# A change to a kernel

A Trainium2 kernel in raw Bass. Each change is traced through the code before it is run; then its result is given, and at the end why.

## The inputs

From the reference program:

~~~python
kernel_name = 'mk_adj_resnorm_d2_adj_r2_e39ee8'
~~~

The reference program's inputs, by name, type and shape:

~~~text
x: float32 [4096, 128]
adj: float32 [4096, 4096]
L0_gnn_d_list: float32 [3, 4096]
L0_gnn_weight: float32 [128, 128]
L0_gnn_filt: float32 [3, 4096]
L0_gnn_bias: float32 [128]
L1_gnn_W_in: float32 [128, 128]
L1_gnn_W_out: float32 [128, 128]
~~~

## The kernel

This version passes the check below.

~~~python
from contextlib import ExitStack
import concourse.bass as bass
from concourse import mybir
F32 = mybir.dt.float32
F32R = mybir.dt.float32r
BF16 = mybir.dt.bfloat16
ALU = mybir.AluOpType
ACT = mybir.ActivationFunctionType
AX_X = mybir.AxisListType.X
P = 128
TPB = 4
BLK = P * TPB
HALF = BLK // 2
RING = 6
EPS = 1e-5
WARM = 6
def graph_kernel(nc, xT_b, x_t, adj_b, adjT_b, coef_t, W0, bias, W_in, W_out, ident_d, out):
    NB = adj_b.shape[0]
    NT = NB * TPB
    KD = coef_t.shape[2]
    ROWS4 = [3, 4, 2, 5, 1, 6, 0, 7]
    phase1 = [((I + 1 + k) % NB, I) for I in range(NB) for k in range(NB)]
    phase2 = [(J, I) for I in range(NB - 2, -1, -1) for J in range(NB - 1, I, -1)]
    phase3 = [(I, J) for J in range(NB) for I in range(NB - 1, -1, -1)]
    phase4 = [(J, I) for I in ROWS4 for J in range(I + 1)]
    N1 = len(phase1)
    N2 = N1 + len(phase2)
    N3 = N2 + len(phase3)
    N4 = N3 + len(phase4)
    chunks = phase1 + phase2 + phase3 + phase4
    HELD = [N1 - 4, N1 - 3, N1 - 2]
    last2 = {I: N1 + k for k, (J, I) in enumerate(phase2) if J == I + 1}
    last4 = [n for n in range(N3, N4) if chunks[n][0] == chunks[n][1]]
    y_behind = {N1 + 3: [N1]}
    for n in range(N1 + 4, N2):
        done = sum(len(m) for m in y_behind.values())
        many = 2 if n == N1 + 6 else 1
        y_behind[n] = list(range(N1 + done, N1 + done + many))
    y_rest = list(range(N1 + sum(len(m) for m in y_behind.values()), N2))
    turn1 = {NB * I + NB + 1: I for I in range(NB - 1)}
    diag1 = {NB * I + NB + 3: I for I in range(NB - 1)}
    rank = {}
    def ranked(n):
        rank[n] = len(rank) + 1
    for n in range(N1):
        if chunks[n][0] != chunks[n][1] and n not in HELD:
            ranked(n)
        if n in diag1:
            ranked(NB * diag1[n] + NB - 1)
    for n in HELD + [N1 - 1]:
        ranked(n)
    for n in range(N1, N2):
        for m in y_behind.get(n, []):
            ranked(m)
    for n in y_rest + list(range(N2, N4)):
        ranked(n)
    NAT_Z, NAT_O, NAT_H, NAT_Y = NB, 2 * NB, 3 * NB, 4 * NB
    with ExitStack() as ctx:
        def sb(name, shape, dt=F32):
            return ctx.enter_context(nc.sbuf_tensor(name, shape, dt))
        def pb(name, banks):
            return ctx.enter_context(nc.psum_tensor(name, [P, banks, BLK], F32))
        def sem(name):
            return ctx.enter_context(nc.semaphore(name))
        CHUNK = 4 * TPB * BLK
        ring_at = nc.sbuf_top // 64 * 64 - 2 * RING * CHUNK
        raw, lo, hi = [], [], []
        for r in range(RING):
            at = ring_at + 2 * r * CHUNK
            raw.append(nc.alloc_sbuf_tensor_at(f"raw{r}", [P, TPB, BLK], F32, offset=at))
            lo.append(nc.alloc_sbuf_tensor_at(f"lo{r}", [P, TPB, BLK], F32R, offset=at))
            hi.append(nc.alloc_sbuf_tensor_at(f"hi{r}", [P, TPB, BLK], F32R, offset=at + CHUNK))
        x_hi = sb("x_hi", [P, NT, P], F32R)
        x_lo = sb("x_lo", [P, NT, P], F32R)
        v_hi = sb("v_hi", [P, NT, P], F32R)
        v_lo = sb("v_lo", [P, NT, P], F32R)
        rows = sb("rows", [P, NT, P])
        part = sb("part", [P, NB - 1, BLK])
        turned = sb("turned", [P, 2, BLK])
        w0 = sb("w0", [P, P])
        w_in = sb("w_in", [P, P])
        w_out = sb("w_out", [P, P])
        ident = sb("ident", [P, P])
        bias_b = sb("bias_b", [P, P])
        coef = sb("coef", [P, 2, KD, NT])
        ctmp = sb("ctmp", [P, KD, NT])
        scale = sb("scale", [P, NT])
        sums = sb("sums", [P, NT, NB])
        deg = sb("deg", [P, 2, NT])
        dtmp = sb("dtmp", [P, 3, NT])
        eps = sb("eps", [P, 1])
        stats = sb("stats", [P, TPB, 6])
        mv = sb("mv", [P, 2, TPB, 2])
        std = sb("std", [P, 2, TPB])
        rstd = sb("rstd", [P, 2, TPB])
        newt = sb("newt", [P, TPB])
        shift = sb("shift", [P, 2, TPB])
        warm = sb("warm", [P, BLK], BF16)
        assert nc.sbuf_base <= ring_at
        accA = pb("accA", 2)
        accB = pb("accB", 2)
        nat = pb("nat", 2)
        accC = pb("accC", 2)
        acc4 = [accA[:, 0], accA[:, 1], accC[:, 0], accC[:, 1]]
        s_w0 = sem("w0_loaded")
        s_xT = [sem(f"xT_loaded{b}") for b in range(NB)]
        s_x = sem("x_loaded")
        s_small = sem("small_loaded")
        s_piece = [sem(f"first_chunk_loaded{t}") for t in range(TPB)]
        s_raw = [sem(f"raw_loaded{r}") for r in range(RING)]
        s_st = sem("out_stored")
        s_warm = sem("warm_ready")
        s_xhi = sem("x_hi_ready")
        s_hi0 = sem("first_hi_ready")
        s_hi = sem("hi_ready")
        s_tz = sem("turned_by_act")
        s_ys = sem("y_part_saved")
        s_std = sem("deviation_ready")
        s_lp = sem("last_part_saved")
        s_out = sem("out_ready")
        s_xlo = sem("x_lo_ready")
        s_lo0 = sem("first_lo_ready")
        s_lo = sem("lo_ready")
        s_v = sem("v_ready")
        s_os = sem("o_taken")
        s_ty = sem("turned_y_ready")
        s_nat = sem("nat_read")
        s_x1 = sem("x1_ready")
        s_var = sem("variance_ready")
        s_rs = sem("scale_shift_ready")
        s_dve = sem("dve_step")
        s_rel = sem("chunks_released")
        s_z1 = sem("z_done")
        s_o = sem("o_done")
        s_n = sem("nat_filled")
        s_h = sem("last_half_done")
        small = [(ident[:], ident_d), (coef[:], coef_t),
                 (bias_b[:], bias.rearrange("(a f) -> a f", a=1).broadcast_to([P, P])),
                 (w_out[:], W_out), (w_in[:], W_in)]
        block = ctx.enter_context(nc.Block())
        def block_of(I):
            return slice(TPB * I, TPB * I + TPB)
        def loads(n):
            return 16 * (n // RING + (1 if n % RING else 0))
        @block.sync
        def _(sp):
            def load(n):
                if n >= RING:
                    sp.wait_ge(s_rel, rank[n - RING])
                a, b = chunks[n]
                src = adj_b if N2 <= n < N3 else adjT_b
                sp.dma_start(raw[n % RING][:], src[a, b]).then_inc(s_raw[n % RING], 16)
            def store(r, tiles):
                I = ROWS4[r]
                lo_t, hi_t = TPB * I + tiles[0], TPB * I + tiles[-1] + 1
                sp.dma_start(out[P * lo_t:P * hi_t, :].rearrange("(t p) f -> p t f", p=P),
                             rows[:, lo_t:hi_t, :]).then_inc(s_st, 16)
            J, I = chunks[0]
            for t in range(TPB):
                sp.dma_start(raw[0][:, t], adjT_b[J, I, :, t]).then_inc(s_piece[t], 16)
            for n in range(1, N4):
                if n < NB:
                    b = chunks[n][0]
                    sp.dma_start(rows[:, block_of(b)].rearrange("p t f -> p (t f)"), xT_b[b]).then_inc(s_xT[b], 16)
                load(n)
                if n == NB - 1:
                    for dst, s in small:
                        sp.dma_start(dst, s).then_inc(s_small, 16)
                if 2 * NB <= n < 3 * NB:
                    b = n - 2 * NB
                    sp.wait_ge(s_xlo, NB)
                    sp.dma_start(rows[:, block_of(b)], x_t[:, block_of(b)]).then_inc(s_x, 16)
                if n - 14 in last4:
                    r = last4.index(n - 14)
                    sp.wait_ge(s_out, r + 1)
                    store(r, range(TPB))
            for r in range(NB - 1):
                if last4[r] + 14 >= N4:
                    sp.wait_ge(s_out, r + 1)
                    store(r, range(TPB))
            for h in range(2):
                sp.wait_ge(s_out, NB + h)
                store(NB - 1, range(2 * h, 2 * h + 2))
            sp.wait_ge(s_st, 16 * (NB + 1))
        @block.scalar
        def _(act):
            def split(n):
                slot = n % RING
                K, C = chunks[n]
                if n:
                    act.wait_ge(s_raw[slot], loads(n))
                if n < N1 or N2 <= n < N3:
                    for t in range(TPB):
                        if n == 0:
                            act.wait_ge(s_piece[t], 16)
                        last = nc.scalar.activation(hi[slot][:, t], raw[slot][:, t], ACT.Copy,
                                                    accum_out=sums[:, TPB * K + t, C:C + 1])
                        if n == 0:
                            last.then_inc(s_hi0, 1)
                else:
                    last = nc.scalar.activation(hi[slot][:], raw[slot][:], ACT.Copy)
                if n:
                    last.then_inc(s_hi, 1)
            def x_parts(n):
                b = chunks[n][0]
                act.wait_ge(s_n, n + 1)
                nc.scalar.activation(x_hi[:, block_of(b)], nat[:, n % 2].rearrange("p (t f) -> p t f", t=TPB),
                                     ACT.Copy).then_inc(s_xhi, 1)
            def turn_z(I):
                act.wait_ge(s_z1, I + 1)
                if I >= 2:
                    act.wait_ge(s_n, NAT_Z + I - 1)
                nc.scalar.activation(turned[:, I % 2], accA[:, I % 2], ACT.Copy).then_inc(s_tz, 1)
            def turn_h(J):
                act.wait_ge(s_rel, rank[N2 + NB * J + NB - 1])
                act.wait_ge(s_n, NAT_H + J - 1)
                nc.scalar.activation(turned[:, J % 2], accB[:, J % 2], ACT.Copy).then_inc(s_tz, 1)
            def save_y(I):
                act.wait_ge(s_rel, rank[last2[I]])
                act.wait_ge(s_os, 2 * NB - 1 - I)
                nc.scalar.activation(part[:, I], accA[:, I % 2], ACT.Copy).then_inc(s_ys, 1)
            def deviation(k, at):
                act.wait_ge(s_var, k + 1)
                nc.scalar.activation(std[:, k % 2, at], mv[:, k % 2, at, 1], ACT.Sqrt,
                                     bias=eps[:, 0:1]).then_inc(s_std, 1)
            def put_out(k, r, tiles):
                act.wait_ge(s_rs, k - NB + 1)
                for t in tiles:
                    row = TPB * ROWS4[r] + t
                    last = nc.scalar.activation(rows[:, row], rows[:, row], ACT.Identity,
                                                bias=shift[:, k % 2, t:t + 1], scale=rstd[:, k % 2, t:t + 1])
                last.then_inc(s_out, 1)
            act.dma_start(w0[:], W0).then_inc(s_w0, 16)
            b = chunks[0][0]
            act.dma_start(rows[:, block_of(b)].rearrange("p t f -> p (t f)"), xT_b[b]).then_inc(s_xT[b], 16)
            def row_end(n, behind):
                return (n - behind - (NB - 1)) // NB if (n - behind) % NB == NB - 1 else -1
            for n in range(N4):
                if n < NB:
                    x_parts(n)
                split(n)
                I = row_end(n, 2)
                if 0 <= I < NB - 1 and n < N1 + 2:
                    turn_z(I)
                if n == N1 + 1:
                    turn_z(NB - 1)
                for I in range(NB - 1, -1, -1):
                    if n == (N1 + 4 if I == NB - 1 else last2[I] + (5 if I == NB - 2 else 4)):
                        deviation(NB - 1 - I, slice(0, TPB))
                for I in range(NB - 2, -1, -1):
                    if n == last2[I] + 5:
                        save_y(I)
                J = row_end(n - N2, 3)
                if n >= N2 and 0 <= J < NB:
                    turn_h(J)
                for r in range(NB - 1):
                    if n == last4[r] + 7:
                        put_out(NB + r, r, range(TPB))
                    if n == last4[r] + 6:
                        deviation(NB + r, slice(0, TPB))
            act.wait_ge(s_rel, rank[N4 - 2])
            act.wait_ge(s_ty, NB - 1)
            nc.scalar.activation(part[:, NB - 2], acc4[(NB - 1) % 4], ACT.Copy).then_inc(s_lp, 1)
            for h in range(2):
                deviation(2 * NB - 1 + h, slice(2 * h, 2 * h + 2))
                put_out(2 * NB - 1 + h, NB - 1, range(2 * h, 2 * h + 2))
        @block.vector
        def _(dve):
            steps = [0]
            def then(ins):
                steps[0] += 1
                ins.then_inc(s_dve, 1)
                dve.wait_ge(s_dve, steps[0])
            def low(n):
                slot = n % RING
                if n == 0:
                    for t in range(TPB):
                        dve.wait_ge(s_hi0, t + 1)
                        nc.vector.tensor_tensor(lo[slot][:, t], raw[slot][:, t], hi[slot][:, t],
                                                ALU.subtract).then_inc(s_lo0, 1)
                    return
                dve.wait_ge(s_hi, n)
                nc.vector.tensor_tensor(lo[slot][:], raw[slot][:], hi[slot][:], ALU.subtract).then_inc(s_lo, 1)
            def x_parts(n):
                b = chunks[n][0]
                dve.wait_ge(s_xhi, n + 1)
                nc.vector.tensor_tensor(x_lo[:, block_of(b)], nat[:, n % 2].rearrange("p (t f) -> p t f", t=TPB),
                                        x_hi[:, block_of(b)], ALU.subtract).then_inc(s_xlo, 1)
            def inverse(k):
                then(nc.vector.tensor_reduce(dtmp[:, 0], sums[:], AX_X, ALU.add))
                then(nc.vector.tensor_scalar(dtmp[:, 1], dtmp[:, 0], 0.0, None, ALU.is_gt))
                then(nc.vector.tensor_tensor(dtmp[:, 2], dtmp[:, 0], dtmp[:, 1], ALU.mult))
                then(nc.vector.tensor_scalar(dtmp[:, 1], dtmp[:, 1], -1.0, 1.0, ALU.mult, ALU.add))
                then(nc.vector.tensor_tensor(dtmp[:, 0], dtmp[:, 1], dtmp[:, 2], ALU.add))
                then(nc.vector.reciprocal(deg[:, k], dtmp[:, 0]))
            def scales():
                dve.wait_ge(s_small, 16 * len(small))
                then(nc.vector.tensor_tensor(ctmp[:], coef[:, 0], coef[:, 1], ALU.mult))
                then(nc.vector.tensor_tensor(ctmp[:], ctmp[:], coef[:, 0], ALU.mult))
                then(nc.vector.tensor_tensor(scale[:], ctmp[:, 0], ctmp[:, 1], ALU.add))
                for k in range(2, KD):
                    then(nc.vector.tensor_tensor(scale[:], scale[:], ctmp[:, k], ALU.add))
            def biased(b):
                dve.wait_ge(s_x, 16 * NB)
                for t in range(TPB * b, TPB * b + TPB):
                    last = nc.vector.tensor_tensor(rows[:, t], rows[:, t], bias_b[:], ALU.add)
                then(last)
            def v_block(I):
                dve.wait_ge(s_n, NAT_Z + I + 1)
                v = turned[:, I % 2].rearrange("p (t f) -> p t f", t=TPB)
                for t in range(TPB):
                    last = nc.vector.tensor_scalar(v[:, t], nat[:, I % 2, P * t:P * t + P],
                                                   scale[:, TPB * I + t:TPB * I + t + 1], None, ALU.mult)
                last.then_inc(s_nat, 1)
                dve.wait_ge(s_nat, I + 1)
                then(nc.vector.tensor_copy(v_hi[:, block_of(I)], v))
                nc.vector.tensor_tensor(v_lo[:, block_of(I)], v, v_hi[:, block_of(I)],
                                        ALU.subtract).then_inc(s_v, 1)
            def o_part(I):
                dve.wait_ge(s_rel, rank[NB * I + NB - 1])
                nc.vector.tensor_copy(part[:, I], accB[:, I % 2]).then_inc(s_os, 1)
            def o_sum(I):
                u = 2 * NB - 1 - I
                dve.wait_ge(s_n, NB + u - 1)
                if I == NB - 1:
                    dve.wait_ge(s_v, NB)
                    dve.wait_ge(s_rel, rank[N1 - 1])
                    nc.vector.tensor_copy(turned[:, u % 2], accB[:, I % 2]).then_inc(s_os, 1)
                    return
                dve.wait_ge(s_o, NB - 1 - I)
                dve.wait_ge(s_os, u - 1)
                nc.vector.tensor_tensor(turned[:, u % 2], accB[:, I % 2], part[:, I], ALU.add).then_inc(s_os, 1)
            def moments(k, I, tiles):
                for t in tiles:
                    last = nc.vector.bn_stats(stats[:, t], rows[:, TPB * I + t])
                then(last)
                for t in tiles:
                    last = nc.vector.bn_aggr(mv[:, k % 2, t], stats[:, t])
                last.then_inc(s_var, 1)
            def inverse_std(k, at):
                dve.wait_ge(s_std, k + 1)
                r, var, q = rstd[:, k % 2, at], mv[:, k % 2, at, 1], newt[:, at]
                then(nc.vector.reciprocal(r, std[:, k % 2, at]))
                then(nc.vector.scalar_tensor_tensor(q, var, EPS, r, ALU.add, ALU.mult))
                then(nc.vector.scalar_tensor_tensor(q, q, -0.5, r, ALU.mult, ALU.mult))
                then(nc.vector.scalar_tensor_tensor(r, q, 1.5, r, ALU.add, ALU.mult))
            def x1_block(I):
                k = NB - 1 - I
                dve.wait_ge(s_n, NAT_O + k + 1)
                nc.vector.tensor_tensor(rows[:, block_of(I)], nat[:, k % 2].rearrange("p (t f) -> p t f", t=TPB),
                                        rows[:, block_of(I)], ALU.add).then_inc(s_nat, 1)
                dve.wait_ge(s_nat, NB + k + 1)
                moments(k, I, range(TPB))
            def x1_parts(I):
                k = NB - 1 - I
                inverse_std(k, slice(0, TPB))
                for t in range(TPB):
                    last = nc.vector.tensor_scalar(rows[:, TPB * I + t], rows[:, TPB * I + t], mv[:, k % 2, t, 0:1],
                                                   rstd[:, k % 2, t:t + 1], ALU.subtract, ALU.mult)
                then(last)
                then(nc.vector.tensor_copy(x_hi[:, block_of(I)], rows[:, block_of(I)]))
                nc.vector.tensor_tensor(x_lo[:, block_of(I)], rows[:, block_of(I)], x_hi[:, block_of(I)],
                                        ALU.subtract).then_inc(s_x1, 1)
            def h_block(J):
                dve.wait_ge(s_n, NAT_H + J + 1)
                dve.wait_ge(s_x1, NB)
                for t in range(TPB * J, TPB * J + TPB):
                    last = nc.vector.scalar_tensor_tensor(rows[:, t], nat[:, J % 2, P * (t % TPB):P * (t % TPB) + P],
                                                          deg[:, 0, t:t + 1], rows[:, t], ALU.mult, ALU.add)
                last.then_inc(s_nat, 1)
            def y_sum(r):
                I = ROWS4[r]
                dve.wait_ge(s_rel, rank[last4[r]])
                dve.wait_ge(s_n, NAT_Y + r - 1)
                nc.vector.tensor_tensor(turned[:, r % 2], acc4[r % 4], part[:, I], ALU.add).then_inc(s_ty, 1)
            def out_block(k, r, tiles, e):
                I = ROWS4[r]
                dve.wait_ge(s_n, e + 1)
                dve.wait_ge(s_nat, e - NB)
                if k >= NB + 2:
                    dve.wait_ge(s_out, k - NB - 1)
                for t in tiles:
                    row = TPB * I + t
                    last = nc.vector.scalar_tensor_tensor(rows[:, row], nat[:, e % 2, P * t:P * t + P],
                                                          deg[:, 1, row:row + 1], rows[:, row], ALU.mult, ALU.add)
                last.then_inc(s_nat, 1)
                dve.wait_ge(s_nat, e - NB + 1)
                moments(k, I, tiles)
            def out_scale(k, at):
                inverse_std(k, at)
                nc.vector.scalar_tensor_tensor(shift[:, k % 2, at], mv[:, k % 2, at, 0], -1.0, rstd[:, k % 2, at],
                                               ALU.mult, ALU.mult).then_inc(s_rs, 1)
            nc.vector.memset(warm[:], 0.0).then_inc(s_warm, 1)
            then(nc.vector.memset(eps[:], EPS))
            for n in range(N4):
                if n < NB:
                    x_parts(n)
                low(n)
                if n == NB:
                    scales()
                for I in range(NB - 1):
                    if n == NB * I + NB + 3:
                        v_block(I)
                    if n == NB * I + NB + 6:
                        o_part(I)
                if n >= 30 and (n - 30) % 3 == 0 and (n - 30) // 3 < NB:
                    biased((n - 30) // 3)
                if n == N1 + 1:
                    v_block(NB - 1)
                if n == N1 + 2:
                    o_sum(NB - 1)
                if n == N1 + 3:
                    x1_block(NB - 1)
                    x1_parts(NB - 1)
                    o_sum(NB - 2)
                if n == N1 + 4:
                    x1_block(NB - 2)
                if n == N1 + 5:
                    x1_parts(NB - 2)
                for I in range(NB - 3, -1, -1):
                    if n == last2[I] + (3 if I == NB - 3 else 2):
                        o_sum(I)
                    if n == last2[I] + 4:
                        x1_block(I)
                        x1_parts(I)
                if n == N1 + 8:
                    inverse(0)
                for J in range(NB):
                    if n == N2 + NB * J + NB - 1 + 5:
                        h_block(J)
                if n == N3 + 1:
                    inverse(1)
                for r in range(NB - 1):
                    if n == last4[r] + 6:
                        out_scale(NB + r, slice(0, TPB))
                    if n == last4[r] + 5:
                        out_block(NB + r, r, range(TPB), NAT_Y + r)
                    if n == last4[r] + 3:
                        y_sum(r)
            r = NB - 1
            for h in range(2):
                at = slice(HALF * h, HALF * h + HALF)
                dve.wait_ge(s_lp, 1)
                dve.wait_ge(s_h, h + 1)
                dve.wait_ge(s_n, NAT_Y + r - 1)
                nc.vector.tensor_tensor(turned[:, r % 2, at], accB[:, h, at], part[:, NB - 2, at],
                                        ALU.add).then_inc(s_ty, 1)
                if h == 1:
                    out_block(NB + r, r, range(2), NAT_Y + r)
                    out_scale(NB + r, slice(0, 2))
            out_block(NB + r + 1, r, range(2, TPB), NAT_Y + r + 1)
            out_scale(NB + r + 1, slice(2, TPB))
        @block.tensor
        def _(pe):
            def product(acc, r_hi, r_lo, K, n, first, last):
                h, l = hi[n % RING], lo[n % RING]
                if n:
                    pe.wait_ge(s_hi, n)
                for t in range(TPB):
                    if n == 0:
                        pe.wait_ge(s_hi0, t + 1)
                    nc.tensor.matmul(acc, r_hi[:, TPB * K + t], h[:, t], start=(first and t == 0), stop=False)
                    nc.tensor.matmul(acc, r_lo[:, TPB * K + t], h[:, t], start=False, stop=False)
                if n:
                    pe.wait_ge(s_lo, n)
                for t in range(TPB):
                    if n == 0:
                        pe.wait_ge(s_lo0, t + 1)
                    mm = nc.tensor.matmul(acc, r_hi[:, TPB * K + t], l[:, t], start=False,
                                          stop=(last and t == TPB - 1))
                return mm
            def room(e):
                if 2 <= e < NB + 2:
                    pe.wait_ge(s_xlo, e - 1)
                elif e >= NB + 2:
                    pe.wait_ge(s_nat, e - NB - 1)
            def by_rows(e, u, w, tiles):
                room(e)
                for t in tiles:
                    to = slice(P * t, P * t + P)
                    mm = nc.tensor.matmul(nat[:, e % 2, to], turned[:, u % 2, to], w[:], start=True, stop=True)
                mm.then_inc(s_n, 1)
            def transposes(e, u):
                room(e)
                for t in range(TPB):
                    to = slice(P * t, P * t + P)
                    mm = nc.tensor.transpose(nat[:, e % 2, to], turned[:, u % 2, to], ident[:])
                mm.then_inc(s_n, 1)
            def x_w0(n):
                b = chunks[n][0]
                pe.wait_ge(s_xT[b], 16)
                if n == 0:
                    pe.wait_ge(s_w0, 16)
                room(n)
                for t in range(TPB):
                    mm = nc.tensor.matmul(nat[:, n % 2, P * t:P * t + P], rows[:, TPB * b + t], w0[:],
                                          start=True, stop=True)
                mm.then_inc(s_n, 1)
            def turn_z(I):
                pe.wait_ge(s_tz, I + 1)
                if I == 0:
                    pe.wait_ge(s_small, 16 * len(small))
                transposes(NAT_Z + I, I)
            def turn_o(I):
                pe.wait_ge(s_os, 2 * NB - 1 - I)
                transposes(NAT_O + NB - 1 - I, 2 * NB - 1 - I)
            def o_product(n, first, last):
                J, I = chunks[n]
                pe.wait_ge(s_v, J + 1)
                return product(accB[:, I % 2], v_hi, v_lo, J, n, first, last)
            def o_first(n):
                J, I = chunks[n]
                if J == 0 and I >= 2:
                    pe.wait_ge(s_os, I - 1)
                return o_product(n, J == 0, J == I)
            def y_product(n):
                J, I = chunks[n]
                pe.wait_ge(s_x1, NB - J)
                if J == NB - 1:
                    pe.wait_ge(s_tz, NB)
                    if I <= NB - 4:
                        pe.wait_ge(s_ys, NB - 3 - I)
                product(accA[:, I % 2], x_hi, x_lo, J, n, J == NB - 1, J == I + 1).then_inc(s_rel, 1)
            pe.wait_ge(s_warm, 1)
            for _ in range(WARM):
                nc.tensor.matmul(accC[:, 0], warm[:, 0:P], warm[:], start=True, stop=True)
            x_w0(0)
            for n in range(N1):
                J, I = chunks[n]
                if n < NB:
                    if n + 1 < NB:
                        x_w0(n + 1)
                    pe.wait_ge(s_xlo, n + 1)
                if n % NB == 0 and I >= 2:
                    pe.wait_ge(s_tz, I - 1)
                mm = product(accA[:, I % 2], x_hi, x_lo, J, n, n % NB == 0, J == I)
                if J == I:
                    mm.then_inc(s_z1, 1)
                elif J > I:
                    mm.then_inc(s_rel, 1)
                elif n not in HELD:
                    o_first(n).then_inc(s_rel, 1)
                if n in turn1:
                    turn_z(turn1[n])
                if n in diag1:
                    o_first(NB * diag1[n] + NB - 1).then_inc(s_rel, 1)
            o_first(HELD[0]).then_inc(s_rel, 1)
            turn_z(NB - 1)
            o_first(HELD[1]).then_inc(s_rel, 1)
            o_first(HELD[2]).then_inc(s_rel, 1)
            o_first(N1 - 1).then_inc(s_rel, 1)
            for n in range(N1, N2):
                J, I = chunks[n]
                if J == NB - 1:
                    pe.wait_ge(s_os, 2 * NB - 3 - I)
                mm = o_product(n, J == NB - 1, J == I + 1)
                if J == I + 1:
                    mm.then_inc(s_o, 1)
                if n == N1:
                    turn_o(NB - 1)
                for m in y_behind.get(n, []):
                    y_product(m)
                if n == N1 + 3:
                    turn_o(NB - 2)
                for I in range(NB - 3, 0, -1):
                    if n == last2[I] + (3 if I == NB - 3 else 2):
                        turn_o(I)
            for m in y_rest[:-1]:
                y_product(m)
            turn_o(0)
            y_product(y_rest[-1])
            for n in range(N2, N3):
                I, J = chunks[n]
                pe.wait_ge(s_x1, NB - I)
                if n % NB == N2 % NB:
                    if J < 2:
                        pe.wait_ge(s_os, 2 * NB - 1 - J)
                    else:
                        pe.wait_ge(s_tz, NB + J - 1)
                product(accB[:, J % 2], x_hi, x_lo, I, n, I == NB - 1, I == 0).then_inc(s_rel, 1)
                if n >= N2 + NB and (n - N2) % NB == 2:
                    pe.wait_ge(s_tz, NB + J)
                    by_rows(NAT_H + J - 1, J - 1, w_out, range(TPB))
            r = 0
            for n in range(N3, N4 - 1):
                J, I = chunks[n]
                if J == 0:
                    if r < 2:
                        pe.wait_ge(s_ys, NB - 1)
                    elif r >= 4:
                        pe.wait_ge(s_ty, r - 3)
                mm = product(acc4[r % 4], x_hi, x_lo, J, n, J == 0, J == I or n == N4 - 2)
                mm.then_inc(s_rel, 1)
                if J == I:
                    r += 1
                if n == N3 + 2:
                    pe.wait_ge(s_tz, 2 * NB)
                    by_rows(NAT_H + NB - 1, NB - 1, w_out, range(TPB))
                for q in range(NB - 1):
                    if n == last4[q] + 2:
                        pe.wait_ge(s_ty, q + 1)
                        by_rows(NAT_Y + q, q, w_in, range(TPB))
            n, r = N4 - 1, NB - 1
            J, I = chunks[n]
            h, l = hi[n % RING], lo[n % RING]
            pe.wait_ge(s_tz, 2 * NB)
            pe.wait_ge(s_hi, n)
            pe.wait_ge(s_lo, n)
            for s in range(2):
                at = slice(HALF * s, HALF * s + HALF)
                for t in range(TPB):
                    nc.tensor.matmul(accB[:, s, at], x_hi[:, TPB * J + t], h[:, t, at], start=t == 0, stop=False)
                    nc.tensor.matmul(accB[:, s, at], x_lo[:, TPB * J + t], h[:, t, at], start=False, stop=False)
                if s == 1:
                    pe.wait_ge(s_ty, r + 1)
                    by_rows(NAT_Y + r, r, w_in, range(2))
                for t in range(TPB):
                    mm = nc.tensor.matmul(accB[:, s, at], x_hi[:, TPB * J + t], l[:, t, at], start=False,
                                          stop=t == TPB - 1)
                mm.then_inc(s_h, 1)
            pe.wait_ge(s_ty, r + 2)
            by_rows(NAT_Y + r + 1, r, w_in, range(2, TPB))
def kernel(x, adj, L0_gnn_d_list, L0_gnn_weight, L0_gnn_filt, L0_gnn_bias, L1_gnn_W_in, L1_gnn_W_out):
    import numpy as np
    import concourse.bacc as bacc
    from concourse import mybir
    from concourse.bass_utils import run_bass_kernel_spmd
    x, adj = np.asarray(x), np.asarray(adj)
    N, F = x.shape
    NB, NT = N // BLK, N // P
    levels = [np.asarray(a).reshape(-1, NT, P).transpose(2, 0, 1) for a in (L0_gnn_d_list, L0_gnn_filt)]
    arrays = {
        "xT_b": x.reshape(NB, BLK, F).transpose(0, 2, 1),
        "x_t": x.reshape(NT, P, F).transpose(1, 0, 2),
        "adj_b": adj.reshape(NB, TPB, P, NB, BLK).transpose(0, 3, 2, 1, 4),
        "adjT_b": adj.reshape(NB, BLK, NB, TPB, P).transpose(2, 0, 4, 3, 1),
        "coef_t": np.stack(levels, axis=1),
        "W0": np.asarray(L0_gnn_weight),
        "bias": np.asarray(L0_gnn_bias),
        "W_in": np.asarray(L1_gnn_W_in),
        "W_out": np.asarray(L1_gnn_W_out),
        "ident": np.eye(P, dtype=np.float32),
    }
    nc = bacc.Bacc("TRN2", target_bir_lowering=False, num_devices=1)
    named, args = {}, []
    for name, a in arrays.items():
        named[f"in_{name}"] = np.ascontiguousarray(a)
        args.append(nc.dram_tensor(f"in_{name}", a.shape, mybir.dt.from_np(a.dtype), kind="ExternalInput").ap())
    args.append(nc.dram_tensor("out", (N, F), mybir.dt.float32, kind="ExternalOutput").ap())
    graph_kernel(nc, *args)
    return run_bass_kernel_spmd(nc, [named], core_ids=[0]).results[0]["out"]
~~~

## The check

Each version is built for the chip and then run in the instruction-level simulator with its race detector on. The run must end, and the outputs must be finite and agree with the reference within bounds. A version can fail by a data race, a semaphore race, a deadlock, NaN or inf, wrong values, a read of memory that it has not written, or a refusal by the build. The simulator fills memory that was never written with NaN and refuses most reads of bytes that still belong to an earlier tile.

## Change 1, to the kernel above

~~~diff
--- before.py
+++ after.py
@@ -10,10 +10,9 @@
 P = 128
 TPB = 4
 BLK = P * TPB
-HALF = BLK // 2
 RING = 6
 EPS = 1e-5
-WARM = 6
+WARM = 18
 def graph_kernel(nc, xT_b, x_t, adj_b, adjT_b, coef_t, W0, bias, W_in, W_out, ident_d, out):
     NB = adj_b.shape[0]
     NT = NB * TPB
@@ -54,6 +53,13 @@
             ranked(m)
     for n in y_rest + list(range(N2, N4)):
         ranked(n)
+    order = sorted(rank, key=rank.get)
+    slot_of, landed, landings = [], [], [0] * RING
+    for n in range(N4):
+        slot = n if n < RING else slot_of[order[n - RING]]
+        landings[slot] += 16 if n else 0
+        slot_of.append(slot)
+        landed.append(landings[slot])
     NAT_Z, NAT_O, NAT_H, NAT_Y = NB, 2 * NB, 3 * NB, 4 * NB
     with ExitStack() as ctx:
         def sb(name, shape, dt=F32):
@@ -116,7 +122,7 @@
         s_tz = sem("turned_by_act")
         s_ys = sem("y_part_saved")
         s_std = sem("deviation_ready")
-        s_lp = sem("last_part_saved")
+        s_lh = sem("last_half_turned")
         s_out = sem("out_ready")
         s_xlo = sem("x_lo_ready")
         s_lo0 = sem("first_lo_ready")
@@ -128,40 +134,42 @@
         s_x1 = sem("x1_ready")
         s_var = sem("variance_ready")
         s_rs = sem("scale_shift_ready")
+        s_fin = sem("last_tile_ready")
         s_dve = sem("dve_step")
         s_rel = sem("chunks_released")
         s_z1 = sem("z_done")
         s_o = sem("o_done")
         s_n = sem("nat_filled")
-        s_h = sem("last_half_done")
         small = [(ident[:], ident_d), (coef[:], coef_t),
                  (bias_b[:], bias.rearrange("(a f) -> a f", a=1).broadcast_to([P, P])),
                  (w_out[:], W_out), (w_in[:], W_in)]
         block = ctx.enter_context(nc.Block())
         def block_of(I):
             return slice(TPB * I, TPB * I + TPB)
-        def loads(n):
-            return 16 * (n // RING + (1 if n % RING else 0))
         @block.sync
         def _(sp):
             def load(n):
                 if n >= RING:
-                    sp.wait_ge(s_rel, rank[n - RING])
+                    sp.wait_ge(s_rel, n - RING + 1)
                 a, b = chunks[n]
                 src = adj_b if N2 <= n < N3 else adjT_b
-                sp.dma_start(raw[n % RING][:], src[a, b]).then_inc(s_raw[n % RING], 16)
+                sp.dma_start(raw[slot_of[n]][:], src[a, b]).then_inc(s_raw[slot_of[n]], 16)
+            def load_xT(n):
+                b = chunks[n][0]
+                sp.dma_start(rows[:, block_of(b)].rearrange("p t f -> p (t f)"), xT_b[b]).then_inc(s_xT[b], 16)
             def store(r, tiles):
                 I = ROWS4[r]
                 lo_t, hi_t = TPB * I + tiles[0], TPB * I + tiles[-1] + 1
                 sp.dma_start(out[P * lo_t:P * hi_t, :].rearrange("(t p) f -> p t f", p=P),
                              rows[:, lo_t:hi_t, :]).then_inc(s_st, 16)
+            load_xT(0)
             J, I = chunks[0]
             for t in range(TPB):
                 sp.dma_start(raw[0][:, t], adjT_b[J, I, :, t]).then_inc(s_piece[t], 16)
+            load_xT(1)
             for n in range(1, N4):
-                if n < NB:
-                    b = chunks[n][0]
-                    sp.dma_start(rows[:, block_of(b)].rearrange("p t f -> p (t f)"), xT_b[b]).then_inc(s_xT[b], 16)
+                if n + 1 < NB:
+                    load_xT(n + 1)
                 load(n)
                 if n == NB - 1:
                     for dst, s in small:
@@ -170,25 +178,28 @@
                     b = n - 2 * NB
                     sp.wait_ge(s_xlo, NB)
                     sp.dma_start(rows[:, block_of(b)], x_t[:, block_of(b)]).then_inc(s_x, 16)
-                if n - 14 in last4:
-                    r = last4.index(n - 14)
+                if n - 16 in last4:
+                    r = last4.index(n - 16)
                     sp.wait_ge(s_out, r + 1)
                     store(r, range(TPB))
             for r in range(NB - 1):
-                if last4[r] + 14 >= N4:
+                if last4[r] + 16 >= N4:
                     sp.wait_ge(s_out, r + 1)
                     store(r, range(TPB))
-            for h in range(2):
-                sp.wait_ge(s_out, NB + h)
-                store(NB - 1, range(2 * h, 2 * h + 2))
-            sp.wait_ge(s_st, 16 * (NB + 1))
+            sp.wait_ge(s_out, NB)
+            store(NB - 1, range(0, 2))
+            sp.wait_ge(s_out, NB + 1)
+            store(NB - 1, range(2, 3))
+            sp.wait_ge(s_fin, 1)
+            store(NB - 1, range(3, 4))
+            sp.wait_ge(s_st, 16 * (NB + 2))
         @block.scalar
         def _(act):
             def split(n):
-                slot = n % RING
+                slot = slot_of[n]
                 K, C = chunks[n]
                 if n:
-                    act.wait_ge(s_raw[slot], loads(n))
+                    act.wait_ge(s_raw[slot], landed[n])
                 if n < N1 or N2 <= n < N3:
                     for t in range(TPB):
                         if n == 0:
@@ -231,8 +242,6 @@
                                                 bias=shift[:, k % 2, t:t + 1], scale=rstd[:, k % 2, t:t + 1])
                 last.then_inc(s_out, 1)
             act.dma_start(w0[:], W0).then_inc(s_w0, 16)
-            b = chunks[0][0]
-            act.dma_start(rows[:, block_of(b)].rearrange("p t f -> p (t f)"), xT_b[b]).then_inc(s_xT[b], 16)
             def row_end(n, behind):
                 return (n - behind - (NB - 1)) // NB if (n - behind) % NB == NB - 1 else -1
             for n in range(N4):
@@ -254,16 +263,18 @@
                 if n >= N2 and 0 <= J < NB:
                     turn_h(J)
                 for r in range(NB - 1):
+                    if n == last4[r] + 8:
+                        put_out(NB + r, r, range(TPB))
                     if n == last4[r] + 7:
-                        put_out(NB + r, r, range(TPB))
-                    if n == last4[r] + 6:
                         deviation(NB + r, slice(0, TPB))
-            act.wait_ge(s_rel, rank[N4 - 2])
-            act.wait_ge(s_ty, NB - 1)
-            nc.scalar.activation(part[:, NB - 2], acc4[(NB - 1) % 4], ACT.Copy).then_inc(s_lp, 1)
-            for h in range(2):
-                deviation(2 * NB - 1 + h, slice(2 * h, 2 * h + 2))
-                put_out(2 * NB - 1 + h, NB - 1, range(2 * h, 2 * h + 2))
+            act.wait_ge(s_rel, rank[N4 - 1])
+            act.wait_ge(s_n, NAT_Y + NB - 2)
+            for at in (slice(0, 2 * P), slice(2 * P, 4 * P)):
+                nc.scalar.activation(turned[:, 1, at], acc4[3][:, at], ACT.Copy).then_inc(s_lh, 1)
+            deviation(2 * NB - 1, slice(0, 2))
+            put_out(2 * NB - 1, NB - 1, range(0, 2))
+            deviation(2 * NB, slice(2, 4))
+            put_out(2 * NB, NB - 1, range(2, 3))
         @block.vector
         def _(dve):
             steps = [0]
@@ -272,7 +283,7 @@
                 ins.then_inc(s_dve, 1)
                 dve.wait_ge(s_dve, steps[0])
             def low(n):
-                slot = n % RING
+                slot = slot_of[n]
                 if n == 0:
                     for t in range(TPB):
                         dve.wait_ge(s_hi0, t + 1)
@@ -431,36 +442,37 @@
                 if n == N3 + 1:
                     inverse(1)
                 for r in range(NB - 1):
+                    if n == last4[r] + 7:
+                        out_scale(NB + r, slice(0, TPB))
                     if n == last4[r] + 6:
-                        out_scale(NB + r, slice(0, TPB))
-                    if n == last4[r] + 5:
                         out_block(NB + r, r, range(TPB), NAT_Y + r)
                     if n == last4[r] + 3:
                         y_sum(r)
             r = NB - 1
-            for h in range(2):
-                at = slice(HALF * h, HALF * h + HALF)
-                dve.wait_ge(s_lp, 1)
-                dve.wait_ge(s_h, h + 1)
-                dve.wait_ge(s_n, NAT_Y + r - 1)
-                nc.vector.tensor_tensor(turned[:, r % 2, at], accB[:, h, at], part[:, NB - 2, at],
-                                        ALU.add).then_inc(s_ty, 1)
-                if h == 1:
-                    out_block(NB + r, r, range(2), NAT_Y + r)
-                    out_scale(NB + r, slice(0, 2))
-            out_block(NB + r + 1, r, range(2, TPB), NAT_Y + r + 1)
-            out_scale(NB + r + 1, slice(2, TPB))
+            out_block(NB + r, r, range(0, 2), NAT_Y + r)
+            out_scale(NB + r, slice(0, 2))
+            out_block(NB + r + 1, r, range(2, 4), NAT_Y + r + 1)
+            out_scale(NB + r + 1, slice(2, 4))
+            dve.wait_ge(s_rs, NB + 1)
+            row = TPB * NB - 1
+            k = (NB + r + 1) % 2
+            nc.vector.tensor_scalar(rows[:, row], rows[:, row], mv[:, k, 3, 0:1], rstd[:, k, 3:4],
+                                    ALU.subtract, ALU.mult).then_inc(s_fin, 1)
         @block.tensor
         def _(pe):
             def product(acc, r_hi, r_lo, K, n, first, last):
-                h, l = hi[n % RING], lo[n % RING]
+                h, l = hi[slot_of[n]], lo[slot_of[n]]
                 if n:
                     pe.wait_ge(s_hi, n)
                 for t in range(TPB):
                     if n == 0:
                         pe.wait_ge(s_hi0, t + 1)
                     nc.tensor.matmul(acc, r_hi[:, TPB * K + t], h[:, t], start=(first and t == 0), stop=False)
+                    if n < NB and t == 0:
+                        pe.wait_ge(s_xlo, n + 1)
                     nc.tensor.matmul(acc, r_lo[:, TPB * K + t], h[:, t], start=False, stop=False)
+                if n == 0:
+                    x_w0(1)
                 if n:
                     pe.wait_ge(s_lo, n)
                 for t in range(TPB):
@@ -528,12 +540,12 @@
             for n in range(N1):
                 J, I = chunks[n]
                 if n < NB:
-                    if n + 1 < NB:
-                        x_w0(n + 1)
-                    pe.wait_ge(s_xlo, n + 1)
+                    pe.wait_ge(s_xhi, n + 1)
                 if n % NB == 0 and I >= 2:
                     pe.wait_ge(s_tz, I - 1)
                 mm = product(accA[:, I % 2], x_hi, x_lo, J, n, n % NB == 0, J == I)
+                if n + 2 < NB:
+                    x_w0(n + 2)
                 if J == I:
                     mm.then_inc(s_z1, 1)
                 elif J > I:
@@ -582,14 +594,14 @@
                     pe.wait_ge(s_tz, NB + J)
                     by_rows(NAT_H + J - 1, J - 1, w_out, range(TPB))
             r = 0
-            for n in range(N3, N4 - 1):
+            for n in range(N3, N4):
                 J, I = chunks[n]
                 if J == 0:
                     if r < 2:
                         pe.wait_ge(s_ys, NB - 1)
                     elif r >= 4:
                         pe.wait_ge(s_ty, r - 3)
-                mm = product(acc4[r % 4], x_hi, x_lo, J, n, J == 0, J == I or n == N4 - 2)
+                mm = product(acc4[r % 4], x_hi, x_lo, J, n, J == 0, J == I)
                 mm.then_inc(s_rel, 1)
                 if J == I:
                     r += 1
@@ -597,29 +609,14 @@
                     pe.wait_ge(s_tz, 2 * NB)
                     by_rows(NAT_H + NB - 1, NB - 1, w_out, range(TPB))
                 for q in range(NB - 1):
-                    if n == last4[q] + 2:
+                    if n == last4[q] + 3:
                         pe.wait_ge(s_ty, q + 1)
                         by_rows(NAT_Y + q, q, w_in, range(TPB))
-            n, r = N4 - 1, NB - 1
-            J, I = chunks[n]
-            h, l = hi[n % RING], lo[n % RING]
-            pe.wait_ge(s_tz, 2 * NB)
-            pe.wait_ge(s_hi, n)
-            pe.wait_ge(s_lo, n)
-            for s in range(2):
-                at = slice(HALF * s, HALF * s + HALF)
-                for t in range(TPB):
-                    nc.tensor.matmul(accB[:, s, at], x_hi[:, TPB * J + t], h[:, t, at], start=t == 0, stop=False)
-                    nc.tensor.matmul(accB[:, s, at], x_lo[:, TPB * J + t], h[:, t, at], start=False, stop=False)
-                if s == 1:
-                    pe.wait_ge(s_ty, r + 1)
-                    by_rows(NAT_Y + r, r, w_in, range(2))
-                for t in range(TPB):
-                    mm = nc.tensor.matmul(accB[:, s, at], x_hi[:, TPB * J + t], l[:, t, at], start=False,
-                                          stop=t == TPB - 1)
-                mm.then_inc(s_h, 1)
-            pe.wait_ge(s_ty, r + 2)
-            by_rows(NAT_Y + r + 1, r, w_in, range(2, TPB))
+            r = NB - 1
+            pe.wait_ge(s_lh, 1)
+            by_rows(NAT_Y + r, r, w_in, range(0, 2))
+            pe.wait_ge(s_lh, 2)
+            by_rows(NAT_Y + r + 1, r, w_in, range(2, 4))
 def kernel(x, adj, L0_gnn_d_list, L0_gnn_weight, L0_gnn_filt, L0_gnn_bias, L1_gnn_W_in, L1_gnn_W_out):
     import numpy as np
     import concourse.bacc as bacc
~~~

### Trace

1. Hunks in order.
 - `HALF` goes; `WARM` 6→18.
 - New `order`, `slot_of`, `landings`, `landed` replace `n % RING` and `loads`.
 - Semaphores `s_lp`, `s_h` go; `s_lh`, `s_fin` come.
 - SP: `load` waits `n - RING + 1` on `s_rel`; xT loads move earlier, and block 0's moves from ACT's queue to SP's. Stores lag by 16. The last row is stored as 2+1+1 tiles, total `16 * (NB + 2)`.
 - ACT: slot lookup; `put_out` at +8, `deviation` at +7; new tail into `turned[:, 1]`.
 - DVE: slot lookup; `out_scale` +7, `out_block` +6; new tail with `s_fin`.
 - PE: `s_xhi` wait before the product, `s_xlo` inside it, `x_w0` placed later. Phase 4 runs through N4-1, `by_rows` at +3, new tail.

2. Sizes: `ROWS4` has eight rows, so NB=8, N1=64, N2=92, N3=156, N4=192. `last4` = 159, 164, 167, 173, 175, 182, 183, 191.

3. Does every `slot_of[order[n - RING]]` exist when it is read? The release order starts 0..6, 8, 9, 10, 11, 7, 12. The diagonal chunk 8I+7 follows 8I+11, so `order[k]` is at most k+1. Building slot n reads k=n-6, whose chunk is at most n-5. The list always holds it.

4. Can a load overwrite a live slot? Chunk 13 takes slot `order[7]`=8, slot 2, after `s_rel` ≥ 8, and chunk 8 is the eighth release. Chunk 17 takes `order[11]`=7 after 12 releases. Only PE increments `s_rel`, on matmuls, and the Trainium skill's TensorE page says matmuls start and complete in program order. Each `product` has waited on `s_hi` and `s_lo`, so ACT and DVE have finished with that slot's `raw` too. The emission order must equal `rank`: inline releases, the diagonal after its `diag1` chunk, then 60, 61, 62, 63, then phase 2 by `y_behind`. It does. No live slot is overwritten.

5. Landing counts: chunk 0 adds 0, since it uses `s_piece`; the next occupant of slot 0 expects 16. Other slots expect 16 first, then 16 more per occupant. Two loads on one slot are never in flight together, since the second waits for a release of the first. The counts are exact.

6. Does the new `s_rel` wait stall anything? Chunk 65 now waits for 60 instead of `rank[59]`=59. The 60th release is `o_first(55)`, issued at PE n=59. It needs `s_v` ≥ 7 from `v_block(6)` at DVE n=59, which needs `turn_z(6)` on ACT and PE at n=57. Chunk 59 itself needs only 54 releases. Chunk 66 needs `o_first(60)`, which precedes PE's wait for `s_tz` 8; ACT's `turn_z(7)` comes at n=65, with chunk 65 already allowed. Chunk 70 needs 65 releases, and `y_behind[67]` gives the 65th. No cycle.

7. Start-up. PE runs `x_w0(0)`; ACT raises `s_xhi` to 1; PE waits `s_hi0` 1, takes the first hi matmul, waits `s_xlo` 1, then continues through `s_hi0` 2..4. ACT reaches `split(0)` without needing `x_w0(1)`, and DVE raises `s_xlo` in `x_parts(0)`. Then `x_w0(1)` writes nat bank 1 while accA stays open in another bank. `x_w0(2)` follows product 0 and `room(2)` needs `s_xlo` 1, so bank 0 has been read by both ACT and DVE. ACT's `x_parts(1)` needs `s_n` 2, issued before the lo matmuls. DVE's `low(0)` depends only on `s_hi0`. At n=5 `x_w0(7)` is the last. At n=7 `s_xhi` 8 and `s_xlo` 8 come from `x_parts(7)`, with no further projection needed. All eight blocks are produced.

8. Is x_lo read too early? The wait sits at t=0 before the first `r_lo` matmul; the queue keeps the rest behind it. `o_first(7)` repeats the wait harmlessly.
 In this loop `mm.then_inc` is called after `x_w0(n + 2)`, but on the handle returned by `product`; `x_w0` has its own local `mm`. The increment belongs to the product's final matmul, which completes after its earlier ones.

9. xT loads: SP issues blocks for n=0, 1, then n+1 up to 7 at n=6, ahead of `load(6)`, which waits. Each has its own semaphore, so eight loads match eight waits. The later `x_t` overwrite of `rows` still waits `s_xlo` 8.

10. Phase 4 shift. The last trip is r=6: 183+8=191=N4-1, so `put_out` still runs inside the loop. r=5 has `out_block` at 188, `out_scale` at 189, `put_out` at 190; r=6 has 189, 190, 191. On ACT n=190 `put_out` for r=5 needs `s_rs` from DVE n=189, where it is placed before r=6's `out_block`. That block needs `s_out` 5 (ACT n=183) and `s_n` 39 (PE n=186). PE n=186 needs `y_sum(6)` at DVE n=186 and `s_nat` 29, given by r=4's `out_block` at 181. For r=2, `by_rows` at 170 needs `s_nat` 25 from r=0 at 165. Every dependence points to an earlier or equal trip, and equal ones do not close a loop.

11. Stores: 159+16=175 up to 175+16=191 gives r=0..4; the after-loop test `>= N4` takes r=5, 6. With 2+1+1 tiles that is 7+3=10 stores, 160 increments, equal to 16*10.

12. Last row. `acc4[3]` is accC bank 1; r=7 starts at 184 after `s_ty` 4, so r=3 has been read. Row 7 has no saved upper part: phase 2 covers rows 0..6, so copying `acc4[3]` alone is the full sum. The removed wait on `s_tz` 16 guarded accB, which the tail no longer touches.

13. May ACT write `turned[:, 1]`? It waits `s_rel` 192 and `s_n` 38; the latter means e=37, q=5, the last reader of that half, is done. q=6 uses `turned[:, 0]`. `by_rows` 39 reads columns 0..255 after `s_lh` 1, 40 the rest after 2. `room(39)` needs `s_nat` 30 (r=5), `room(40)` needs 31 (r=6). PE writes nat while ACT reads accC, so the PSUM collision rule of the Trainium skill is not met.

14. DVE and ACT tail. k=15: `s_var` 16, `s_std` 16, `s_rs` 8, `s_out` 8. k=16: `out_block` needs `s_n` 41, `s_nat` 32 and `s_out` 7, so r=6's use of mv/rstd parity 0 is over. Then `s_rs` 9. ACT scales row 30, DVE row 31 with mean `mv[:, 0, 3, 0:1]` and `rstd[:, 0, 3:4]`; the step waits `s_rs` 9, and `then` has awaited rstd. Rows 30 and 31 are disjoint. Both [P, 1] scalars are fp32 in SBUF: legal. (x - mean) * rstd equals the scale-and-shift form.

15. Removed names: no remaining line uses `HALF`, `loads`, `s_lp` or `s_h`. The warm matmuls write only accC bank 0, restarted by r=2 with `start`.

16. No fault was found. The riskiest new access is the early reuse of raw slots by release order, closed by `sp.wait_ge(s_rel, n - RING + 1)` with the matching `slot_of`. The forecast is a pass.

Verdict before the run: it passes the check (chance of passing: 90 in 100).

### Result

The version passed the check. It also gave the right result on a Trainium2 chip.

## Why change 1 passed

A near version failed with a data race:

~~~text
PsumBankConflict: PSUM bank conflict (core 0): DVE READ(accC) and the earlier Activation READ(accC) both use PSUM bank 7, partitions 0-31, and nothing orders them: the earlier instruction is Activation instruction #652 and engine DVE is only synchronized with Activation instructions through #647.
Prior Instruction I-1425 : ACT Activation wait:S[nat_filled]>=38 out=[dt.float32@turned_set+512:[[1024, 128], [1, 256]]] in=[dt.float32@accC_set+512:[[1024, 128], [1, 256]], 0, 1, 0] func=ActivationFunctionType.Copy  update:S[last_half_turned]++1
[cut]
~~~

From that version to this one:

~~~diff
--- before.py
+++ after.py
@@ -270,5 +270,6 @@
             act.wait_ge(s_rel, rank[N4 - 1])
             act.wait_ge(s_n, NAT_Y + NB - 2)
-            nc.scalar.activation(turned[:, 1, 0:2 * P], acc4[3][:, 0:2 * P], ACT.Copy).then_inc(s_lh, 1)
+            for at in (slice(0, 2 * P), slice(2 * P, 4 * P)):
+                nc.scalar.activation(turned[:, 1, at], acc4[3][:, at], ACT.Copy).then_inc(s_lh, 1)
             deviation(2 * NB - 1, slice(0, 2))
             put_out(2 * NB - 1, NB - 1, range(0, 2))
@@ -449,7 +450,4 @@
                         y_sum(r)
             r = NB - 1
-            dve.wait_ge(s_rel, rank[N4 - 1])
-            dve.wait_ge(s_n, NAT_Y + r - 1)
-            nc.vector.tensor_copy(turned[:, r % 2, 2 * P:], acc4[r % 4][:, 2 * P:]).then_inc(s_ty, 1)
             out_block(NB + r, r, range(0, 2), NAT_Y + r)
             out_scale(NB + r, slice(0, 2))
@@ -618,5 +616,5 @@
             pe.wait_ge(s_lh, 1)
             by_rows(NAT_Y + r, r, w_in, range(0, 2))
-            pe.wait_ge(s_ty, r + 1)
+            pe.wait_ge(s_lh, 2)
             by_rows(NAT_Y + r + 1, r, w_in, range(2, 4))
 def kernel(x, adj, L0_gnn_d_list, L0_gnn_weight, L0_gnn_filt, L0_gnn_bias, L1_gnn_W_in, L1_gnn_W_out):
~~~

The tail could most easily have broken where the last row leaves PSUM. `acc4[3]` is accC's second bank, the one the message calls bank 7. The near version split its copy between engines: ACT read columns 0:256 under `s_lh`, and DVE read 256:512 with a `tensor_copy` counted on `s_ty`. Both engines waited for the same PE events, `s_rel` 192 and `s_n` 38, so neither waited for the other. The message names exactly this: a DVE read and an Activation read of one bank, with DVE synchronized only through Activation #647.

Disjoint columns do not help. The message's rule is bank by partitions, and the Trainium skill's PSUM page agrees, counting two reads by different engines as a collision.

In this version `for at in (slice(0, 2 * P), slice(2 * P, 4 * P)):` puts both reads on ACT, and PE takes the halves at `s_lh` 1 and 2. The remaining DVE read of that bank, `y_sum(3)`, is earlier: row 7's first product waits `s_ty` 4, and ACT waits for the last product. Of PSUM, the DVE tail reads only nat.

The trace in hindsight. The forecast was right. Steps 12 and 13 carry the tail: step 12 orders the earlier DVE read of `acc4[3]` through `s_ty` 4, and step 13 gives both copies to ACT after `s_rel` 192 and `s_n` 38. Step 13 tests only PE against ACT for a bank conflict; the pair that failed nearby was DVE against ACT, which step 14 covers only by listing nat as what DVE waits for. Step 16 ranks the slot reuse as riskiest, while the near failure lay in the tail. Step 1's "block 0" is the block of chunk 0, `chunks[0][0]`, which is block 1. The pass settles the slot order and the start-up waits in the simulator, and the chip run gave the right result.

To carry over. When a PSUM evacuation is divided between ScalarE and VectorE, check whether both halves lie in one bank and the same partitions; if so, waiting on the same PE event does not order the two reads.
